# A change to a kernel

A Trainium2 kernel in raw Bass. Each change is traced through the code before it is run; then its result is given, and at the end why.

## The inputs

From the reference program:

~~~python
kernel_name = 'mk_xattn_seq_d4_seqx_r4_c736e4'
~~~

The reference program's inputs, by name, type and shape:

~~~text
x: float32 [8, 512, 256]
ctx_1024: float32 [8, 512, 256]
mask_SxS_fc0: float32 [512, 512]
L0_xattn_ln1_g: float32 [256]
L0_xattn_ln1_b: float32 [256]
L0_xattn_attn_qkv_w: float32 [768, 256]
L0_xattn_attn_qkv_b: float32 [768]
L0_xattn_attn_proj_w: float32 [256, 256]
L0_xattn_attn_proj_b: float32 [256]
L0_xattn_ln2_g: float32 [256]
L0_xattn_ln2_b: float32 [256]
L0_xattn_q_w: float32 [256, 256]
L0_xattn_q_b: float32 [256]
L0_xattn_k_w: float32 [256, 256]
L0_xattn_k_b: float32 [256]
L0_xattn_v_w: float32 [256, 256]
L0_xattn_v_b: float32 [256]
L0_xattn_ca_proj_w: float32 [256, 256]
L0_xattn_ca_proj_b: float32 [256]
L0_xattn_ln3_g: float32 [256]
L0_xattn_ln3_b: float32 [256]
L0_xattn_fc_w: float32 [1024, 256]
L0_xattn_fc_b: float32 [1024]
L0_xattn_proj_w: float32 [256, 1024]
L0_xattn_proj_b: float32 [256]
L1_xattn_Wq: float32 [256, 256]
L1_xattn_bq: float32 [256]
L1_xattn_Wk: float32 [256, 256]
L1_xattn_bk: float32 [256]
L1_xattn_Wv: float32 [256, 256]
L1_xattn_bv: float32 [256]
L1_xattn_Wo: float32 [256, 256]
L1_xattn_bo: float32 [256]
L1_xattn_ln_gamma: float32 [256]
L1_xattn_ln_beta: float32 [256]
L2_xattn_attn_ln_w: float32 [256]
L2_xattn_attn_ln_b: float32 [256]
L2_xattn_q_w: float32 [256, 256]
L2_xattn_q_b: float32 [256]
L2_xattn_k_w: float32 [256, 256]
L2_xattn_v_w: float32 [256, 256]
L2_xattn_v_b: float32 [256]
L2_xattn_o_w: float32 [256, 256]
L2_xattn_o_b: float32 [256]
L2_xattn_cross_ln_w: float32 [256]
L2_xattn_cross_ln_b: float32 [256]
L2_xattn_cq_w: float32 [256, 256]
L2_xattn_cq_b: float32 [256]
L2_xattn_ck_w: float32 [256, 256]
L2_xattn_cv_w: float32 [256, 256]
L2_xattn_cv_b: float32 [256]
L2_xattn_co_w: float32 [256, 256]
L2_xattn_co_b: float32 [256]
L2_xattn_mlp_ln_w: float32 [256]
L2_xattn_mlp_ln_b: float32 [256]
L2_xattn_fc1_w: float32 [1024, 256]
L2_xattn_fc1_b: float32 [1024]
L2_xattn_fc2_w: float32 [256, 1024]
L2_xattn_fc2_b: float32 [256]
L3_xattn_ln_g: float32 [256]
L3_xattn_ln_b: float32 [256]
L3_xattn_wq: float32 [256, 1024]
L3_xattn_bq: float32 [1024]
L3_xattn_wkv: float32 [256, 2048]
L3_xattn_bkv: float32 [2048]
L3_xattn_wo: float32 [1024, 256]
L3_xattn_bo: float32 [256]
~~~

## The kernel

This version passes the check below. Parts that the changes do not touch are left out, as marked.

~~~python
from contextlib import ExitStack
import numpy as np
import concourse.bass as bass
from concourse import mybir
F32 = mybir.dt.float32
F32R = mybir.dt.float32r
BF16 = mybir.dt.bfloat16
ALU = mybir.AluOpType
ACT = mybir.ActivationFunctionType
AX = mybir.AxisListType
P = 128
NB = 8
S = 512
E = 256
NT = S // P
NC = E // P
H = 16
HD = E // H
HS = 64
# ... lines 20 to 24 left out
ATTN = {SELF0: (False, True, False), CROSS0: (True, False, False), CROSS1: (True, False, False),
# ... lines 26 to 29 left out
UNITS = 2 * NB
G = 4
# ... lines 32 to 39 left out
N_COLS = 92
R_V, R_O = 0, 5
N_ROWS = 13
C_ID, C_MQ, C_MK = 0, P, 2 * P
BASE = 1
WCOLS = 4096
def program(nc, x_in, ctx_in, ctx_rows_in, masks_in, shapes_in, cols_in, rows_in, wts, out):
    es = ExitStack()
    with es:
# ... lines 49 to 57 left out
        stk = sb("stk", [P, 32, S], F32R)
        hi = sb("hi", [P, 2, S], F32R)
        lo = sb("lo", [P, 2, S], F32R)
# ... lines 61 to 65 left out
        hT = sb("hT", [P, NC, S])
        mrows = sb("mrows", [P, S])
        few = sb("few", [P, 2, 32])
        spread = nc.dram_tensor("spread", (2, 2 * G, S), F32, kind="Internal").ap()
# ... lines 70 to 113 left out
        LA = pb("LA")
        LB = pb("LB")
        LBt = LB[:, :].rearrange("p (t n) -> p t n", t=2)
# ... lines 117 to 137 left out
        la_full, la_free = sem("la_full"), sem("la_free")
        hi_done, wq_scaled = sem("hi_done"), sem("wq_scaled")
        stack_in = [[sem(f"stack_in{g}_{kind}") for kind in "kq"] for g in range(2)]
# ... lines 141 to 145 left out
        st_full, st_masked, ex_done = sem("st_full"), sem("st_masked"), sem("ex_done")
# ... lines 147 to 151 left out
        op_full, op_evac, x_done = sem("op_full"), sem("op_evac"), sem("x_done")
# ... lines 153 to 163 left out
        def wait(eng, s, v):
            if not isinstance(v, int) or v > 0:
                eng.wait_ge(s, v)
        QUANT_STEPS = 18
        JOINED = (CROSS0, SELF2, CROSS2)
        SCALED = {s: n + 1 for n, s in enumerate([*ATTN, SELF3])}
        def waits(eng, *pairs, apart=False):
            pairs = [(s, v if isinstance(v, int) else eng.to_reg(v)) for s, v in pairs]
            if apart and any(not isinstance(v, int) for _, v in pairs):
                eng.wait_ge(pool_ready, 1)
            for s, v in pairs:
                wait(eng, s, v)
# ... lines 176 to 178 left out
        def addmask_of(s):
            return ATTN[s][2]
        def xt(b, t, n=1):
            return X[:, bass.ds(NT * b + t, n), :]
        def wq(s, m):
            return W[s % 2][:, 512 * m:512 * m + 512].rearrange("p (c o) -> p c o", c=NC)
        def stages(u):
            return dict(a=u < UNITS - 2, m=-1 <= u < UNITS - 1, b=0 <= u < UNITS, tail=u >= 1, op=u >= 2)
        def run_slots(eng, s, slot):
            for u in range(0 if s in JOINED else -2, UNITS if s + 1 in JOINED else UNITS + 1):
                on = stages(u)
                if s in JOINED and u == 0:
                    on.update(tail=True, op=True)
                if s + 1 in JOINED and u >= UNITS - 2:
                    on.update(a=True, m=True)
                slot(u, u % 4, u // 2, (u // 2 + 1) // 2, on)
        def a_of(s, u, b):
            return (s + 1, b + 1 - NB) if isinstance(u, int) and u >= UNITS - 2 else (s, b + 1)
        def m_of(s, u):
# ... lines 198 to 204 stand in the diff
            names = [(name, c) for name in ("tc", "tx") for c in range(NC)] if bs < 0 else []
            if more:
                names += [("kq", n) for n in range(4)] + [("v", 0)]
            if turn:
                names += [(TURNS[r], 0)]
            if more:
                names += [("v", 1)]
            if turn:
                names += [(TURNS[r], 1)]
            return names + ([("o", 0)] if bs >= 1 else [])
        JOB_NO = {}
        for place in [(-1, R3 - 1)] + [(bs, r) for bs in range(NB + 1) for r in range(R3)]:
# ... lines 217 to 220 left out
        class Unit3:
            def __init__(self, bs, r, k=0):
                self.bs, self.r, self.k = bs, r, k
                self.b, self.v = bs + 2 * k, R3 * bs + r + 2 * R3 * k
                self.static = isinstance(k, int)
                self.on = 0 <= bs < NB
                self.more = (bs, r) in [(-1, R3 - 1)] or (self.on and R3 * bs + r + 1 < UNITS3)
                self.tail = R3 * bs + r >= 1
# ... lines 229 to 251 left out
        def _(sp):
            def load_weights(s):
                n = WCOLS if s in MLP_NO else WCOLS // 2
                sp.dma_start(W[s % 2][:, 0:n], wts[s]).then_inc(w_in[s], 16)
                if s in ATTN_NO:
                    r = R_V + ATTN_NO[s]
                    sp.dma_start(brow[:, s % 2, 0, :], rows_in[r:r + 1, :].broadcast_to([P, E])).then_inc(brow_in[s % 2], 16)
                load_output_bias(s)
            def load_output_bias(s):
                r = R_O + s
                sp.dma_start(brow[:, s % 2, 1, :], rows_in[r:r + 1, :].broadcast_to([P, E])).then_inc(brow_in[s % 2], 16)
            sp.dma_start(X[:, 0:NT, :], x_in[:, 0:NT, :]).then_inc(x_loaded, 16)
            sp.dma_start(cols[:, :], cols_in).then_inc(consts_in, 16)
            sp.dma_start(shp, shapes_in).then_inc(consts_in, 16)
            for h in range(2):
                sp.dma_start(cols3[HS * h:HS * h + HS, :], cols_in[h:P:2, C_Q3:C_Q3 + 16]).then_inc(cols3_in, 16)
            sp.dma_start(ident[:, :], shapes_in[:, C_ID:C_ID + P]).then_inc(consts_in, 16)
            load_weights(0)
            sp.dma_start(X[:, NT:NB * NT, :], x_in[:, NT:NB * NT, :]).then_inc(x_loaded, 16)
            def load_ctx(b, par):
                sp.dma_start(ctxT[:, par, :, :], ctx_in[:, bass.ds(NC * b, NC), :]).then_inc(ctx_in_sem[par], 16)
            def attention(s):
                cross, causal, addmask = ATTN[s]
                n = ATTN_NO[s]
                def slot(u, c, b, p, on):
# ... lines 277 to 288 stand in the diff
                    if on["b"]:
# ... lines 290 to 311 stand in the diff
                    sp.dma_start(stk[lo_p:lo_p + 2, G * g:G * g + G, :].bitcast(F32),
                                 mrows[32 * g:32 * g + 2 * G, :]).then_inc(mrow_in[g], 16)
                def move(U, half, g, GBu):
                    waits(sp, (ov_evac, 2 * U + g + 1),
                          (at_ready, BASE + U - 1),
                          (op_full, BASE + 2 * GBu))
                    sp.dma_start(raw[64 * g:64 * g + 64, half, :], ovs[0:P:2, g, :]).then_inc(ov_moved[g], 16)
                    sp.dma_start(few[64 * g:64 * g + 64, half, :], ovs[1:P:32, g, :].rearrange("h (c n) -> h c n", n=32)).then_inc(ov_moved[g], 16)
                def spread_rows(U, half):
                    sp.wait_ge(recip_done, U + 1)
                    sp.dma_start(spread[half].rearrange("h (c n) -> (h c) n", n=32), few[:, half, :]).then_inc(spread_out, 16)
                def widen(U, half):
                    waits(sp, (spread_out, 16 * (U + 1)), (at_ready, BASE + U))
                    rows = spread[half].rearrange("h (a n) -> h a n", a=1).broadcast_to([2 * G, HD, S])
                    sp.dma_start(sums[:, half, :], rows).then_inc(spread_in, 16)
                if cross and s not in JOINED:
                    load_ctx(0, 0)
                    load_ctx(1, 1)
                def with_stack1(u, c, b, p, on):
                    slot(u, c, b, p, dict(on, stack1=on["m"]))
                run_slots(sp, s, with_stack1)
            def layer3(s):
                for part in (2, 3):
                    sp.dma_start(W[0][:, 2048 * (part - 2):2048 * (part - 1)],
                                 wts[s][:, 2048 * part:2048 * part + 2048]).then_inc(w3_late, 16)
                def load_ctx_rows(b):
                    sp.dma_start(XH[:, :, :], ctx_rows_in[:, bass.ds(NT * b, NT), :]).then_inc(ctx_rows_loaded, 16)
                def slot(u):
                    if u.r == 0 and u.norm_next:
                        turned = JOB_NO[-1, R3 - 1, ("tx", 1)] if u.bs == 0 else JOB_NO[u.bs - 1, 2, ("tx", 1)] + 64 * u.k
                        sp.wait_ge(job3_full, turned + 1)
                        load_ctx_rows(u.b + 1)
                    if u.r == R3 - 1 and u.out:
                        sp.wait_ge(job3_free, job3(u, "o") + 1)
                        sp.dma_start(out[:, bass.ds(NT * (u.b - 1), NT), :], xt(u.b - 1, 0, NT)).then_inc(stored, 16)
                    if u.bs == NB:
                        for t in range(NT):
                            sp.wait_ge(job3_free, JOB_NO[NB, t, ("o", 0)] + 1)
                            sp.dma_start(out[:, NT * (NB - 1) + t:NT * (NB - 1) + t + 1, :], xt(NB - 1, t)).then_inc(stored, 16)
                load_ctx_rows(0)
                run_slots3(sp, slot)
                sp.wait_ge(stored, 16 * (NB - 1 + NT))
            def load_next(s):
                wait(sp, x_done, NB * s)
                if s + 1 < SELF3:
                    load_weights(s + 1)
                elif s + 1 == SELF3:
                    sp.dma_start(qk3_raw[:, :], wts[SELF3][:, 0:WCOLS]).then_inc(w_in[SELF3], 16)
                    load_output_bias(SELF3)
                if s == CROSS1:
                    sp.dma_start(mask_q, masks_in[:, 0:NT, :]).then_inc(masks_loaded, 16)
                    sp.dma_start(mask_k, masks_in[:, NT:2 * NT, :]).then_inc(masks_loaded, 16)
# ... lines 364 to 366 left out
            sp.wait_ge(pool_ready, 1)
            for s in range(8):
                if s not in JOINED:
                    wait(sp, x_done, NB * s)
# ... lines 371 to 377 left out
        def _(pe):
            def mm(o, l, r, start=True, stop=True):
                return nc.tensor.matmul(o, l, r, start=start, stop=stop)
            def transpose_x(s, b, c, bank):
                if c == 0:
                    pe.wait_ge(xh_ready, NB * s + b + 1)
                return turn_tiles(c, bank)
# ... lines 385 to 388 left out
            def attention(s):
                n = ATTN_NO[s]
                def slot(u, c, b, p, on):
                    half, par = c % 2, c // 2
                    U, GB = UNITS * n + u, NB * n + b
                    GB1 = NB * n + b + 1
                    sa, ba = a_of(s, u, b)
                    if on["a"]:
                        cross_a = ATTN[sa][0]
                        source = ctxT[:, 1 - par] if cross_a else hT
                    se, _ = end_of(s, u, b)
                    if isinstance(u, int) and u == UNITS - 2 and on["a"]:
                        weights_ready(s + 1)
                    turned = 2 * U + (2 if on["b"] else 0) + (1 if on["m"] else 0)
                    for i in range(8):
                        g = i // 4
                        if on["m"] and i % 4 == 0:
                            for kind in range(2):
                                pe.wait_ge(stack_in[g][kind], 48 * (U + 2))
                        if on["b"] and i % 4 == 0:
                            pe.wait_ge(mrow_in[g], 16 * (U + 1))
                        for j in range(4):
                            if j % 2 == 0:
                                for jj in (j, j + 1):
                                    if on["m"]:
                                        max_tile(ATTN[m_of(s, u)][1], U + 1, 1 - half, i, jj)
                                    if on["b"]:
                                        score_tile(U, half, i, jj)
                            at = (i, j)
                            if j == (3 if ATTN[s][1] else 1) and on["b"] and i > 0:
                                values(ATTN[s][1], U, half, par, i - 1)
                            causal_e = ATTN[s - 1 if isinstance(u, int) and u == 0 and s in JOINED else s][1]
                            if at == (0, 3 if causal_e else 1) and on["tail"]:
# ... lines 422 to 447 stand in the diff
                    if c == 0:
                        job(GBj, k)
                    last = mm(LA[:, :], w[:, c, P * half:P * half + P], source[:, c, :], c == 0, c == NC - 1)
                    if c == NC - 1:
                        last.then_inc(la_full, 1)
                def project_values(GBj, w, source, j, t):
                    if t == 0:
                        job(GBj, J_V + j)
                    tok = slice(P * (2 * j + t), P * (2 * j + t) + P)
                    for c in range(NC):
                        last = mm(LAt[:, t, :], source[:, c, tok], w[:, c, :], c == 0, c == NC - 1)
                    if t == 1:
                        last.then_inc(la_full, 1)
                def max_tile(causal, U, half, i, qt):
                    step = 4 * i + qt
                    at, bank = 32 * U + step, MAXB[step % 3]
                    wait(pe, mx_red, at - (1 if step < 2 else 2))
                    lo_p, k_n = 64 * half, P * (qt + 1) if causal else S
                    q = stk[lo_p:lo_p + 3 * HD, i, P * qt:P * qt + P]
                    mm(bank[:, 0:k_n], q, stk[lo_p:lo_p + 3 * HD, 8 + i, 0:k_n]).then_inc(mx_full, 1)
                def score_tile(U, half, i, h):
                    _, causal, addmask = ATTN[s]
                    at, head, kt = 32 * U + 4 * i + h, G * (i // 4) + h, i % 4
                    wait(pe, ex_done, at - 1)
                    lo_p, q0 = 64 * half, P * kt if causal else 0
                    k = stk[lo_p:lo_p + ROWS, 8 + head, P * kt:P * kt + P]
                    last = mm(ST[h % 2][:, q0:S], k, stk[lo_p:lo_p + ROWS, head, q0:S], True,
# ... lines 475 to 478 left out
                    last.then_inc(st_full, 1)
                def values(causal, U, half, vpar, i):
                    g, kt = i // 4, i % 4
                    if kt == 0:
                        wait(pe, ov_evac, 2 * U + g)
                    pe.wait_ge(*((cleared, 8 * U + i + 1) if causal else (ex_done, 4 * (8 * U + i + 1))))
                    q0 = P * kt if causal else 0
                    for h in range(G):
# ... lines 487 to 489 left out
                def turn_max(U, half, g, ops):
                    pe.wait_ge(max_split, 2 * U + g + 1)
                    wait(pe, mt_evac, 2 * U + g)
                    wait(pe, op_evac, BASE + ops)
# ... lines 494 to 496 left out
                def project_out(so, GBo, j, t, turned):
                    if t == 0:
                        pe.wait_ge(at_ready, BASE + 2 * (GBo + 1))
                        wait(pe, mt_evac, turned)
                        wait(pe, op_evac, BASE + 2 * GBo + j)
# ... lines 502 to 504 left out
                    if t == 1:
                        last.then_inc(op_full, 1)
                run_slots(pe, s, slot)
            def mlp(s):
# ... lines 509 to 511 left out
                def turn(b):
                    MB = NB * m + b
                    for c, bank in enumerate((LA, LB)):
                        wait(pe, ml_evac, 2 * (MB - 1) + c + 1)
                        transpose_x(s, b, c, bank).then_inc(ml_full, 1)
                def batch(b, more):
                    MB = NB * m + b
                    pe.wait_ge(ml_evac, 2 * (MB + 1))
                    for f in range(NF):
                        wait(pe, gelu_done, NF * MB + f - 3)
# ... lines 522 to 527 left out
                    for j in range(2):
                        wait(pe, pr_evac, 2 * (MB - 1) + j + 1)
# ... lines 530 to 539 left out
            def layer3(s):
# ... lines 541 to 580 left out
                def scores(u, t):
                    pair, qt, T = t // NT, t % NT, u.step(t)
                    k_n, tok = P * (qt + 1), slice(P * qt, P * qt + P)
                    for h in range(2):
                        if not u.static or T >= 2:
                            pe.wait_ge(ex3_done, 2 * T - 3 + h)
                        rows = slice(HS * h, HS * h + HS)
                        q, k = (QK[rows, u.r % 2, pair, kind, :] for kind in (1, 0))
                        mm(S3[h][t % 2][:, 0:k_n], q[:, tok], k[:, 0:k_n]).then_inc(sc3_full, 1)
                def turn(u, t):
                    qt, T = t % NT, u.step(t)
                    for h in range(2):
                        pe.wait_ge(nm3_done, 2 * T + h + 1)
                        wait(pe, tp3_evac[h], T)
# ... lines 595 to 598 left out
                def values(u, pair):
# ... lines 600 to 602 left out
                    wait(pe, at3_done, Q)
# ... lines 604 to 609 left out
                def free_bank(n):
                    wait(pe, job3_free, n)
                def project(u, n):
                    free_bank(job3(u, "kq", n))
                    kind, bl = n % 2, 2 * ((u.r + 1) % R3) + n // 2
                    even = (u.bs + (u.r + 1) // R3) % 2
                    w, source = ((w_k, cT3[even]), (w_q, hT3[even]))[kind]
                    for c in range(NC):
                        last = mm(JOB3[:, :], w[:, c, P * bl:P * bl + P], source[:, c, :], c == 0, c == NC - 1)
                    last.then_inc(job3_full, 1)
                def project_values(u, j):
                    free_bank(job3(u, "v", j))
                    rv, even = (u.r + 1) % R3, (u.bs + (u.r + 1) // R3) % 2
                    for t in range(2):
                        tok = slice(P * (2 * j + t), P * (2 * j + t) + P)
                        for c in range(NC):
                            last = mm(JOB3t[:, t, :], cT3[even][:, c, tok], w_v[:, c, E * rv:E * rv + E], c == 0, c == NC - 1)
                    last.then_inc(job3_full, 1)
                def turn_batch(u, name, c, N):
                    if c == 0:
                        pe.wait_ge(xh_ready, N + 1)
# ... lines 631 to 654 left out
            for s in range(8):
                if s not in JOINED:
                    wait(pe, x_done, NB * s)
                    pe.wait_ge(w_in[s], 16)
                if s in ATTN:
                    if s == CROSS1:
                        pe.wait_ge(quant, 4)
                        pe.wait_ge(ones_set, 1)
                        mm(LA[:, 0:4], ones, qabs[:, :]).then_inc(quant_pe, 1)
                        pe.wait_ge(quant, QUANT_STEPS)
                    if s not in JOINED:
# ... lines 666 to 674 left out
        def _(act):
# ... lines 676 to 678 left out
            def attention(s):
                cross, causal, addmask = ATTN[s]
                n = ATTN_NO[s]
                def slot(u, c, b, p, on):
                    half, U, GB1 = c % 2, UNITS * n + u, NB * n + b + 1
                    sa, _ = a_of(s, u, b)
                    for i in range(8):
                        for h in range(G):
                            if on["b"]:
                                exp_tile(u, U, i, h)
                            at = (i, h)
                            causal_e = ATTN[s - 1 if isinstance(u, int) and u == 0 and s in JOINED else s][1]
                            if at == ((1, 0) if causal_e else (0, 2)) and on["tail"]:
# ... lines 692 to 707 stand in the diff
                        wait(act, stack_in[g][kind], 48 * (U + 2))
                    at = (C_K, C_Q)[kind] + 2 * ATTN_NO[sa] + half
                    nc.scalar.activation(hi[:, kind, :], LA[:, :], ACT.Identity, bias=cols[:, at:at + 1]).then_inc(hi_done, 1)
                def product_out(U, g):
                    act.wait_ge(pv_done, 8 * U + 4 * (g + 1))
                    wait(act, ov_moved[g], 32 * U)
                    nc.scalar.activation(ovs[:, g, :], OUT[:, :], ACT.Copy).then_inc(ov_evac, 1)
                def exp_tile(u, U, i, h):
                    at, q0 = 32 * U + 4 * i + h, P * (i % 4) if causal else 0
                    if h == 0:
                        wait(act, pv_done, 8 * U + i - 1)
                    if addmask and h not in MASKED_BY_PE:
                        act.wait_ge(st_masked, 8 * u + i + 1)
                    else:
                        act.wait_ge(st_full, at + 1)
                    nc.scalar.activation(Pr[:, i % 2, h, q0:S], ST[h % 2][:, q0:S], ACT.Exp).then_inc(ex_done, 1)
                def rows_out(U, g):
                    act.wait_ge(mt_full, 2 * U + g + 1)
                    wait(act, mrow_in[g], 16 * U)
                    nc.scalar.activation(mrows[32 * g:32 * g + 2 * G, :], LB[0:2 * G, :], ACT.Copy).then_inc(mt_evac, 1)
                run_slots(act, s, slot)
            def mlp(s):
                m = MLP_NO[s]
                def turned(b):
                    for c, bank in enumerate((LA, LB)):
                        act.wait_ge(ml_full, 2 * (NB * m + b) + c + 1)
                        nc.scalar.activation(hT[:, c, :], bank[:, :], ACT.Identity, **scale_shift(s, c)).then_inc(ml_evac, 1)
# ... lines 735 to 747 left out
            def layer3(s):
# ... lines 749 to 777 left out
                def projected(u, n):
                    act.wait_ge(job3_full, job3(u, "kq", n) + 1)
                    kind, bl = n % 2, 2 * ((u.r + 1) % R3) + n // 2
# ... lines 781 to 783 left out
                def turned_out(u, t):
                    pair, qt, T = t // NT, t % NT, u.step(t)
                    act.wait_ge(tp3_full, 2 * T + 1)
                    if qt == 0:
                        wait(act, pv3_done, 2 * u.v + pair - 1)
# ... lines 789 to 802 left out
            for s in range(8):
                if s not in JOINED:
                    wait(act, x_done, NB * s)
                if s in ATTN:
# ... lines 807 to 812 left out
        def _(dve):
            def statistics(N, rows, t):
                if t == 0:
                    wait(dve, ln_mv, NT * N)
                nc.vector.bn_stats(st6[:, t, :], rows).then_inc(ln_stats, 1)
            def combine(N):
                waits(dve, (xh_ready, N), apart=True)
                for t in range(NT):
                    waits(dve, (ln_stats, NT * N + t + 1), apart=True)
                    nc.vector.bn_aggr(mv[:, t, :], st6[:, t, :]).then_inc(ln_mv, 1)
            def layer_norm(N, tile):
                for t in range(NT):
                    statistics(N, tile(t), t)
                combine(N)
            def layer_norm_x(N, b):
                layer_norm(N, lambda t: xt(b, t))
            def add_to_x(b, j, bank, done):
                nc.vector.tensor_tensor(xt(b, 2 * j, 2), bank, xt(b, 2 * j, 2), ALU.add).then_inc(done, 1)
            def attention(s):
                cross, causal, addmask = ATTN[s]
                n = ATTN_NO[s]
                def slot(u, c, b, p, on):
                    half, par = c % 2, c // 2
# ... lines 836 to 842 stand in the diff
                            wait(dve, max_split, 2 * (U + 1) - 3 + i // 4)
                        for j in range(4):
                            if on["m"]:
                                max_tile(m_of(s, u), U + 1, 1 - half, i, j)
# ... lines 847 to 867 stand in the diff
                    waits(dve, (mx_full, at + 1), apart=addmask or causal)
                    bank, m = MAXB[(4 * i + qt) % 3], mx[:, half, i // 4, qt, i % 4:i % 4 + 1]
                    if addmask:
                        nc.vector.tensor_tensor_reduce(bank[:, :], bank[:, :], mask_q[:, qt, :], 1.0, -3.0e38,
                                                       ALU.add, ALU.max, m).then_inc(mx_red, 1)
                    elif causal:
                        k_n = P * (qt + 1)
                        nc.vector.tensor_tensor_reduce(bank[:, 0:k_n], bank[:, 0:k_n], later0[:, S - k_n:S], 1.0, -3.0e38,
                                                       ALU.add, ALU.max, m).then_inc(mx_red, 1)
                    else:
                        nc.vector.tensor_reduce(m, bank[:, :], AX.X, ALU.max).then_inc(mx_red, 1)
                def add_mask(u, U, i, h):
                    at = 32 * U + 4 * i + h
                    dve.wait_ge(st_full, at + 1)
# ... lines 882 to 887 left out
                def low_part(sa, U, half, kind):
                    dve.wait_ge(hi_done, 2 * (U + 2) + kind + 1)
                    at = (C_K, C_Q)[kind] + 2 * ATTN_NO[sa] + half
                    nc.vector.scalar_tensor_tensor(lo[:, kind, :], LA[:, :], cols[:, at:at + 1], hi[:, kind, :].bitcast(F32),
                                                   ALU.add, ALU.subtract).then_inc(la_free, 1)
                def values_out(sa, GBj, vpar, j):
                    dve.wait_ge(la_full, JOBS * GBj + J_V + j + 1)
                    to = Vh[:, vpar, 2 * j:2 * j + 2, :, :].rearrange("p t h (d two) -> p t h d two", two=2)[:, :, :, :, 0]
                    bias = brow[:, sa % 2, 0:1, :].rearrange("p t (h d) -> p t h d", h=H).broadcast_to([P, 2, H, HD])
                    nc.vector.tensor_tensor(to, LAt[:, :, :].rearrange("p t (h d) -> p t h d", h=H), bias, ALU.add).then_inc(la_free, 1)
# ... lines 898 to 921 left out
            def quantize():
# ... lines 923 to 929 left out
                nc.vector.tensor_scalar(gam, LA[:, 0:4], 1.0 / (E * E), None, ALU.mult).then_inc(quant, 1)
# ... lines 931 to 946 left out
            def layer3(s):
# ... lines 948 to 980 left out
                def smallest(u, t):
                    qt, T = t % NT, u.step(t)
                    k_n = P * (qt + 1)
                    for h in range(2):
                        waits(dve, (sc3_full, 2 * T + h + 1), apart=True)
# ... lines 986 to 992 left out
                def turned_out(u, t):
                    pair, qt, T = t // NT, t % NT, u.step(t)
                    dve.wait_ge(tp3_full, 2 * T + 2)
                    if qt == 0:
                        wait(dve, pv3_done, 2 * u.v + pair - 1)
# ... lines 998 to 1000 left out
                def values_out(u, j):
                    if j == 0 and u.on:
                        wait(dve, pv3_done, 2 * u.v)
                    dve.wait_ge(job3_full, job3(u, "v", j) + 1)
                    nc.vector.tensor_copy(V3[:, (u.r + 1) % 2, 2 * j:2 * j + 2, :], JOB3t[:, :, :]).then_inc(job3_free, 1)
# ... lines 1006 to 1026 left out
            for n, done in enumerate((op_full, op_evac, at_ready)):
                nc.vector.memset(qst[:, n:n + 1], 0.0).then_inc(done, BASE)
# ... lines 1029 to 1045 left out
            for s in range(8):
                if s not in JOINED:
                    wait(dve, x_done, NB * s)
# ... lines 1049 to 1060 left out
        def _(pool):
            def layer_norm(N, rows, turned=None, turned_at=0):
                rows_scale(N)
                rows_centre(N, rows, turned, turned_at)
                rows_times(N)
            def rows_scale(N):
                waits(pool, (ln_mv, NT * (N + 1)),
                      (xh_ready, N), apart=True)
                nc.gpsimd.tensor_scalar(rstd[:, 0, :], mv[:, :, 1], EPS, None, ALU.add).then_inc(ln_pool, 1)
                pool.wait_ge(ln_pool, 3 * N + 1)
                nc.gpsimd.tensor_tensor(rstd[:, 1, :], rstd[:, 0, :], mhalf[:, :], ALU.pow).then_inc(ln_pool, 1)
            def rows_centre(N, rows, turned=None, turned_at=0):
                pool.wait_ge(ln_pool, 3 * N + 2)
                if turned is not None:
                    wait(pool, turned, turned_at)
                nc.gpsimd.tensor_tensor(XH[:, :, :], rows, mv[:, :, 0:1].broadcast_to([P, NT, E]),
                                        ALU.subtract).then_inc(ln_pool, 1)
            def rows_times(N):
                pool.wait_ge(ln_pool, 3 * N + 3)
                nc.gpsimd.tensor_tensor(XH[:, :, :], XH[:, :, :], rstd[:, 1, :].rearrange("p (t a) -> p t a", a=1).broadcast_to([P, NT, E]),
                                        ALU.mult).then_inc(xh_ready, 1)
            def add_bias(s, b):
                bias = brow[:, s % 2, 1:2, :].broadcast_to([P, NT, E])
                nc.gpsimd.tensor_tensor(xt(b, 0, NT), xt(b, 0, NT), bias, ALU.add).then_inc(x_done, 1)
            def split_max(half, g, hi_sem, lo_sem, at):
                nc.gpsimd.tensor_copy(mhl[:, half, g, :, 0:G], mx[:, half, g, :, :]).then_inc(hi_sem, 1)
                pool.wait_ge(hi_sem, at + 1)
                nc.gpsimd.tensor_tensor(mhl[:, half, g, :, G:2 * G], mx[:, half, g, :, :],
                                        mhl[:, half, g, :, 0:G].bitcast(F32), ALU.subtract).then_inc(lo_sem, 1)
            def attention(s):
                n = ATTN_NO[s]
                causal = ATTN[s][1]
# ... lines 1093 to 1125 stand in the diff
                    add_bias(*end_of(s, u, b))
                def clear(U, i):
                    waits(pool, (ex_done, 4 * (8 * U + i + 1)), apart=True)
                    q0 = P * (i % 4)
                    tile = Pr[:, i % 2, :, q0:q0 + P]
                    nc.gpsimd.affine_select(tile, tile, [[0, G], [1, P]], ALU.is_ge, 0.0, 0, -1).then_inc(cleared, 1)
                def maxima(U, half, g):
                    waits(pool, (mx_red, 32 * U + 16 * (g + 1)),
                          (mt_full, 2 * (U - 2) + g + 1), apart=True)
                    split_max(half, g, max_hi, max_split, 2 * U + g)
                run_slots(pool, s, slot)
            def mlp(s):
                m = MLP_NO[s]
                def batch(b, more):
                    if more:
                        layer_norm(NB * s + b + 1, xt(b + 1, 0, NT), ml_full, 2 * (NB * m + b + 1))
                    pool.wait_ge(pr_evac, 2 * (NB * m + b + 1))
                    add_bias(s, b)
                layer_norm(NB * s, xt(0, 0, NT))
# ... lines 1145 to 1148 left out
            def layer3(s):
                def slot(u):
                    for t in range(STEPS3):
                        if t >= 1 and u.on:
                            normalize(u, t - 1)
                        if t == 0 and u.tail:
# ... lines 1155 to 1159 left out
                def normalize(u, t):
                    qt, T = t % NT, u.step(t)
                    k_n = P * (qt + 1)
                    waits(pool, (inv3_done, T + 1), apart=True)
# ... lines 1164 to 1166 left out
                def norm_part(u, t):
                    N = norm3(u.b + 1, u.r - 1)
# ... lines 1169 to 1177 left out
                def add_bias(b):
                    bias = brow[:, s % 2, 1:2, :].broadcast_to([P, NT, E])
                    nc.gpsimd.tensor_tensor(xt(b, 0, NT), xt(b, 0, NT), bias, ALU.add).then_inc(xb3_done, 1)
# ... lines 1181 to 1188 left out
            for half in range(2):
                lo_p = 64 * half + 32
                pool.wait_ge(pool_init, half + 1)
                nc.gpsimd.memset(stk[lo_p:lo_p + 32, 8:16, :].bitcast(F32), -1.0).then_inc(pool_init, 1)
# ... lines 1193 to 1196 left out
            nc.gpsimd.tensor_scalar(cols[:, C_Q:C_Q + 10], cols[:, C_Q:C_Q + 10], HD ** -0.5, None, ALU.mult).then_inc(pool_init, 1)
# ... lines 1198 to 1203 left out
            for s in range(8):
                if s not in JOINED:
                    wait(pool, x_done, NB * s)
# ... lines 1207 to 1235 left out
def kernel(**inputs):
# ... lines 1237 to 1241 left out
    weights, cols, rows = [None] * 8, np.zeros((P, N_COLS), np.float32), np.zeros((N_ROWS, E), np.float32)
# ... lines 1243 to 1293 left out
~~~

## The check

Each version is built for the chip and then run in the instruction-level simulator with its race detector on. The run must end, and the outputs must be finite and agree with the reference within bounds. A version can fail by a data race, a semaphore race, a deadlock, NaN or inf, wrong values, a read of memory that it has not written, or a refusal by the build. The simulator fills memory that was never written with NaN and refuses most reads of bytes that still belong to an earlier tile.

## Change 1, to the kernel above

~~~diff
--- before.py
+++ after.py
@@ -198,7 +198,15 @@
             return s + 1 if isinstance(u, int) and u == UNITS - 1 else s
         def end_of(s, u, b):
             return (s - 1, NB - 1) if isinstance(u, int) and u == 0 else (s, b - 1)
-        J_T, J_K, J_Q, J_V, JOBS = 0, (2, 6), (3, 7), 4, 8
+        J_T, J_K, J_Q, J_V, JOBS = 0, (2, 4), (3, 5), 6, 8
+        def norm_of(s, u):
+            if u == -2:
+                return s, 0
+            if u % 2 and (u + 1 < UNITS - 2 or s + 1 in JOINED and u < UNITS):
+                return a_of(s, u + 1, (u + 1) // 2)
+            return None
+        def sums_of(s, u):
+            return u >= 3 or u == 1 and s in JOINED
         TURNS = {1: "tc", 2: "tx"}
         def jobs_of(bs, r):
             more, turn = R3 * bs + r + 1 < UNITS3, r in TURNS and 0 <= bs < NB - 1
@@ -277,12 +285,9 @@
                     half, U, GB = c % 2, UNITS * n + u, NB * n + b
                     if isinstance(u, int) and u == 1:
                         load_next(s)
-                    loads_ctx = not isinstance(u, int) or 2 <= u < UNITS - 2
-                    if cross and half == 0 and loads_ctx:
-                        sp.wait_ge(la_full, JOBS * (GB - 1) + J_K[1] + 1)
-                        load_ctx(b + 1, 1 - c // 2)
                     if on["stack1"]:
-                        stack(U + 1, 1 - half, 1, GB + half)
+                        for kind in range(2):
+                            stack(U + 1, 1 - half, 1, GB + half, kind)
                     if on["tail"]:
                         move(U - 1, 1 - half, 1, GB - 1 + half)
                         spread_rows(U - 1, 1 - half)
@@ -290,22 +295,26 @@
                         max_rows(U, half, 1)
                     if on["tail"]:
                         widen(U - 1, 1 - half)
+                    if cross and half == 0 and 0 <= b < NB - 2:
+                        sp.wait_ge(la_full, JOBS * (GB + 1))
+                        load_ctx(b + 2, c // 2)
+                    if on["a"]:
+                        stack(U + 2, half, 0, GB + 1, 0)
+                    if on["b"]:
+                        move(U, half, 0, GB)
+                    if on["a"]:
+                        stack(U + 2, half, 0, GB + 1, 1)
                     if on["m"]:
                         max_rows(U + 1, 1 - half, 0)
-                    if on["a"]:
-                        stack(U + 2, half, 0, GB + 1)
-                    if on["b"]:
-                        move(U, half, 0, GB)
-                def stack(U, half, g, GBj):
-                    free = (st_full, 32 * (U - 2) + 16 * (g + 1))
-                    for kind, parts in ((0, (hi, lo, hi)), (1, (hi, hi, lo))):
-                        parts_in = (la_free, JOBS * GBj + (J_K, J_Q)[kind][half] + 1)
-                        waits(sp, *([free, parts_in] if kind == 0 else [parts_in]))
-                        at = (8 if kind == 0 else 0) + G * g
-                        for r, part in enumerate(parts):
-                            lo_p = 64 * half + HD * r
-                            sp.dma_start(stk[lo_p:lo_p + HD, at:at + G, :].bitcast(F32),
-                                         part[64 * g:64 * g + 64, kind, :].bitcast(F32)).then_inc(stack_in[g][kind], 16)
+                def stack(U, half, g, GBj, kind):
+                    if kind == 0:
+                        wait(sp, st_full, 32 * (U - 2) + 16 * (g + 1))
+                    sp.wait_ge(la_free, JOBS * GBj + (J_K, J_Q)[kind][half] + 1)
+                    at = (8 if kind == 0 else 0) + G * g
+                    for r, part in enumerate(((hi, lo, hi), (hi, hi, lo))[kind]):
+                        lo_p = 64 * half + HD * r
+                        sp.dma_start(stk[lo_p:lo_p + HD, at:at + G, :].bitcast(F32),
+                                     part[64 * g:64 * g + 64, kind, :].bitcast(F32)).then_inc(stack_in[g][kind], 16)
                 def max_rows(U, half, g):
                     sp.wait_ge(mt_evac, 2 * U + g + 1)
                     lo_p = 64 * half + 3 * HD
@@ -422,26 +431,26 @@
                                 values(causal_e, U - 1, 1 - half, par if half else 1 - par, 7)
                             if at == (2, 0) and on["b"]:
                                 turn_max(U, half, 1, 2 * (GB - 1 + half))
-                            if at == (4, 2) and on["m"]:
+                            if at == (5, 2) and on["m"]:
                                 turn_max(U + 1, 1 - half, 0, 2 * (GB - 1 + half))
                             if half == 0 and on["op"] and at in ((6, 2), (6, 3)):
                                 project_out(se, GB - 1, 0, j - 2, turned)
                             if half == 0 and on["op"] and at in ((7, 2), (7, 3)):
                                 project_out(se, GB - 1, 1, j - 2, turned)
                             if on["a"]:
-                                if half == 0 and at in ((2, 3), (3, 3)):
-                                    job(GB1, J_T + i - 2)
-                                    transpose_x(sa, ba, i - 2, LA).then_inc(la_full, 1)
-                                if at in (((4, 2), (4, 3)) if half == 0 else ((2, 2), (3, 2))):
-                                    c = at[1] - 2 if half == 0 else i - 2
-                                    if cross_a and c == 0:
+                                if half == 0 and at in ((0, 2), (1, 2)):
+                                    job(GB1, J_T + i)
+                                    transpose_x(sa, ba, i, LA).then_inc(la_full, 1)
+                                k_at = 2 if half == 0 else 0
+                                if at in ((k_at, 2), (k_at + 1, 2)):
+                                    if cross_a and i == k_at:
                                         pa = p if sa == s else 0
                                         pe.wait_ge(ctx_in_sem[1 - par], 16 * (4 * CROSS_NO[sa] + pa + 1))
-                                    project(GB1, J_K[half], wq(sa, 1), half, source, c)
-                                if at in (((5, 2), (5, 3)) if half == 0 else ((4, 3), (5, 2))):
-                                    project(GB1, J_Q[half], wq(sa, 0), half, hT, i - 4 if half else j - 2)
-                                if half == 1 and at in ((0, 2), (0, 3), (1, 2), (1, 3)):
-                                    project_values(GB1, wq(sa, 2), source, i, j - 2)
+                                    project(GB1, J_K[half], wq(sa, 1), half, source, i - k_at)
+                                if at in ((k_at + 2, 2), (k_at + 3, 2)):
+                                    project(GB1, J_Q[half], wq(sa, 0), half, hT, i - k_at - 2)
+                                if half == 1 and i >= 4 and j == 2:
+                                    project_values(GB1, wq(sa, 2), source, (i - 4) // 2, i % 2)
                 def job(GBj, k):
                     wait(pe, la_free, JOBS * GBj + k)
                 def project(GBj, k, w, half, source, c):
@@ -692,16 +701,16 @@
                                 product_out(U - 1, 1)
                             if at == (2, 1) and on["b"]:
                                 rows_out(U, 1)
-                            if at == (4, 3) and on["m"]:
+                            if at == (5, 3) and on["m"]:
                                 rows_out(U + 1, 0)
                             if at == ((5, 0) if causal else (4, 2)) and on["b"]:
                                 product_out(U, 0)
-                            if half == 0 and at in ((3, 0), (4, 0)) and on["a"]:
-                                c = i - 3
+                            if half == 0 and at in ((1, 0), (2, 0)) and on["a"]:
+                                c = i - 1
                                 act.wait_ge(la_full, JOBS * GB1 + J_T + c + 1)
                                 nc.scalar.activation(hT[:, c, :], LA[:, :], ACT.Identity, **scale_shift(sa, c)).then_inc(la_free, 1)
-                            if at in (((5, 1), (6, 1)) if half == 0 else ((3, 3), (5, 3))) and on["a"]:
-                                high_part(sa, U, GB1, half, i - 5 if half == 0 else (i - 3) // 2)
+                            if at in (((4, 0), (6, 0)) if half == 0 else ((2, 1), (4, 0))) and on["a"]:
+                                high_part(sa, U, GB1, half, (i - 4) // 2 if half == 0 else (i - 2) // 2)
                 def high_part(sa, U, GBj, half, kind):
                     act.wait_ge(la_full, JOBS * GBj + (J_K, J_Q)[kind][half] + 1)
                     for g in range(2):
@@ -836,7 +845,8 @@
                     U, GB = UNITS * n + u, NB * n + b
                     sa, ba = a_of(s, u, b)
                     se, be = end_of(s, u, b)
-                    if isinstance(u, int) and u == UNITS - 2 and on["a"]:
+                    norm = norm_of(s, u)
+                    if u == UNITS - 2 and on["a"]:
                         prepare(s + 1)
                     for i in range(8):
                         if on["m"] and i % 4 == 0:
@@ -847,21 +857,28 @@
                             if on["b"] and addmask and j not in MASKED_BY_PE:
                                 add_mask(u, U, i, j)
                             at = (i, j)
-                            if i == 0 and half == 0 and on["a"]:
-                                if j == 0 and sa > 0:
-                                    wait(dve, x_done, NB * (sa - 1) + ba + 1)
-                                statistics(NB * sa + ba, xt(ba, j), j)
-                            if at == (1, 0) and half == 0 and on["a"]:
-                                combine(NB * sa + ba)
+                            if i == 0 and norm is not None:
+                                sn, bn = norm
+                                if j == 0 and sn > 0:
+                                    wait(dve, x_done, NB * (sn - 1) + bn + 1)
+                                statistics(NB * sn + bn, xt(bn, j), j)
+                            if at == (1, 0) and norm is not None:
+                                combine(NB * sn + bn)
                             if at == (1, 3) and on["tail"]:
                                 invert(U, 1 - half)
-                            if at in (((5, 2), (6, 2)) if half == 0 else ((4, 0), (6, 0))) and on["a"]:
-                                low_part(sa, U, half, i - 5 if half == 0 else (i - 4) // 2)
-                            if at in ((7, 0), (7, 3)) and half == 0 and on["op"]:
-                                dve.wait_ge(op_full, BASE + 2 * (GB - 1) + (1 if j == 0 else 2))
-                                add_to_x(be, 0 if j == 0 else 1, LBt, op_evac)
-                            if at in ((1, 1), (2, 1)) and half == 1 and on["a"]:
-                                values_out(sa, GB + 1, 1 - par, i - 1)
+                            if at in (((4, 1), (6, 1)) if half == 0 else ((2, 2), (4, 1))) and on["a"]:
+                                low_part(sa, U, half, (i - 4) // 2 if half == 0 else (i - 2) // 2)
+                            if half == 0 and on["op"] and at == (7, 1):
+                                output_sum(se, be, GB, 0)
+                            if half == 0 and on["op"] and at == (7, 3) and u == UNITS:
+                                output_sum(se, be, GB, 1)
+                            if half == 1 and at == (0, 1) and sums_of(s, u):
+                                output_sum(*end_of(s, u - 1, b), GB, 1)
+                            if at in ((6, 0), (7, 3)) and half == 1 and on["a"]:
+                                values_out(sa, GB + 1, 1 - par, i - 6)
+                def output_sum(se, be, GB, part):
+                    dve.wait_ge(op_full, BASE + 2 * (GB - 1) + part + 1)
+                    add_to_x(be, part, LBt, op_evac)
                 def max_tile(sm, U, half, i, qt):
                     _, causal, addmask = ATTN[sm]
                     at = 32 * U + 4 * i + qt
@@ -1093,33 +1110,43 @@
                 def slot(u, c, b, p, on):
                     half = c % 2
                     U, GB = UNITS * n + u, NB * n + b
-                    first = isinstance(u, int) and u == 0
-                    if on["tail"] and ATTN[s - 1 if first else s][1]:
+                    norm = norm_of(s, u)
+                    if norm is not None:
+                        N, rows = NB * norm[0] + norm[1], xt(norm[1], 0, NT)
+                    clears = causal and on["b"]
+                    if on["tail"] and ATTN[s - 1 if u == 0 else s][1]:
                         clear(U - 1, 7)
                     if on["b"]:
                         maxima(U, half, 1)
-                    if causal and on["b"]:
+                    if clears:
                         clear(U, 0)
-                    if half == 0 and on["a"]:
-                        sa, ba = a_of(s, u, b)
-                        layer_norm(NB * sa + ba, xt(ba, 0, NT), la_full, JOBS * GB + 2)
-                    if causal and half == 1 and (not isinstance(u, int) or u >= 3):
-                        biased(u - 1, b, GB)
-                    if causal and on["b"]:
-                        for i in (1, 2, 3):
-                            clear(U, i)
+                    if norm is not None:
+                        rows_scale(N)
+                    if clears:
+                        clear(U, 1)
+                    if norm is not None:
+                        rows_centre(N, rows, la_full, JOBS * (GB + u % 2) + 2)
+                    if clears:
+                        clear(U, 2)
+                    if norm is not None:
+                        rows_times(N)
+                    if clears:
+                        clear(U, 3)
                     if on["m"]:
                         maxima(U + 1, 1 - half, 0)
-                    if causal and on["b"]:
+                    if clears:
                         clear(U, 4)
                     if on["tail"]:
                         pool.wait_ge(spread_in, 16 * U)
                         nc.gpsimd.tensor_tensor(raw[:, 1 - half, :], raw[:, 1 - half, :], sums[:, 1 - half, :],
                                                 ALU.mult).then_inc(at_ready, 1)
-                    if causal and on["b"]:
-                        for i in (5, 6):
-                            clear(U, i)
-                    if half == 0 and on["op"] and not causal:
+                    if clears:
+                        clear(U, 5)
+                    if half == 1 and sums_of(s, u):
+                        biased(u - 1, b, GB)
+                    if clears:
+                        clear(U, 6)
+                    if u == UNITS:
                         biased(u, b, GB)
                 def biased(u, b, GB):
                     pool.wait_ge(op_evac, BASE + 2 * GB)
~~~

### Trace

1. The diff, hunk by hunk.
- Job table: `J_K, J_Q, J_V` become (2,4), (3,5), 6, with `JOBS` still 8. `norm_of` and `sums_of` are new.
- SP slot: the ctx prefetch moves and loads `b + 2` into `ctxT[c // 2]`. `stack` takes `kind`, and `move(U, half, 0, GB)` goes between the two kinds.
- PE slot: `turn_max` moves to (5,2). T, K, Q and V jobs on bank LA get new places.
- ACT slot: `rows_out` moves to (5,3), and the hT and `high_part` places move.
- DVE slot: statistics and combine move to odd units. `low_part` and `values_out` move. Output sum part 1 moves to the next odd unit at (0,1).
- DVE `output_sum` is a new helper on LB, `op_full` and `op_evac`.
- Pool slot: the layer norm is split between clears. `biased` moves to odd units, after the `at_ready` product, or to `u == UNITS`.

2. Do the LA job numbers match PE order? Even unit: T at (0,2) and (1,2) are jobs 0 and 1; K at (2,2),(3,2) is job 2; Q at (4,2),(5,2) is job 3. Odd unit: K at (0,2),(1,2) is 4; Q at (2,2),(3,2) is 5; V at i = 4,5 is 6 and at i = 6,7 is 7. Each frees once: ACT for T, `low_part` for K and Q, `values_out` for V. `job` waits `la_free` at `JOBS * GBj + k`, so every writer of LA follows the previous reader.

3. Does the norm cover every batch? u = -2 gives (s,0); u = -1 gives `a_of(s, 0, 0)` = (s,1); u = 11 gives (s,7). With s+1 joined, u = 13 gives `a_of(s, 14, 7)` = (s+1,0) and u = 15 gives (s+1,1). The joined stage starts at u = 0 and transposes batch 1 there, so `xh_ready` gets N in order.

4. Is XH overwritten under a transpose? `rows_centre` waits `la_full` for `JOBS * (GB + u % 2) + 2`. At u = -1 of stage 0, GB = -1, so the value is 2: both transposes of batch 0. At u = 5, GB = 2 gives 26, and the batch transposed in u = 4 has GB1 = 3, whose T jobs end at 26. That wait closes it.

5. ctxT: at u = 0, SP waits `la_full` 8 × (GB + 1), all jobs of the batch GB, then overwrites the half that batch used. Batches 0 and 1 come from `load_ctx(0, 0)` and `load_ctx(1, 1)` for an unjoined stage; the preload of a joined one is in the omitted lines and is untouched.

6. Vh: V1 of the next batch is written by DVE at (7,3). When a following A part exists, PE's `job(GB1, J_T)` at (0,2) waits `la_free` 8·GB1, before the first `values(…, 0)` at i = 1. At u = 14 without an A part, `max_tile` waits on `mx_red` of DVE tiles issued after that write; the Trainium skill calls VectorE strict FIFO.

7. LB: at an odd unit `turn_max(U, half, 1, 2 * GB)` at (2,0) waits `op_evac` BASE + 2·GB. DVE's part 1 now comes at (0,1) of that same odd unit and gives exactly that count. In an even unit `turn_max` at (5,2) precedes `project_out` at (6,2), which waits `mt_evac`. Part 1 of `project_out` waits for `op_evac` of part 0, which DVE supplies at (7,1); the tiles DVE needs up to there are issued by PE at (7,0). No cycle on this bank.

8. Who now raises `x_done` for the last batch of a stage followed by a joined one? The earlier stage ends at u = 15, so `if u == UNITS: biased(u, b, GB)` is never reached there. In the joined stage `sums_of(s, 1)` is true, so Pool runs `biased(0, b, GB)` in slot u = 1; `end_of(s, 0, b)` is (s-1, 7). The resulting `x_done` is NB·s. The removed `if half == 0 and on["op"] and not causal` used to do this in slot 0.

9. Who waits for that count? SP slot u = 1 begins with `load_next(s)`, whose first line is `wait(sp, x_done, NB * s)`. For the joined stage CROSS0 following SELF0, with n = 1, this is a nonzero value, 8 if the stage index is 1. Question: can Pool get to `biased` while SP stands there?

10. Pool slot u = 1 has, before `biased`, the block under `on["tail"]`: `pool.wait_ge(spread_in, 16 * U)`. U = 16 + 1 = 17, so 272 is needed. `spread_in` gains 16 per `widen`. SP's slot 0 of CROSS0 ran `widen(U - 1)` with U - 1 = 15, total 256. The seventeenth comes from `widen(16, …)` in SP slot u = 1, after `load_next(s)`, the group-1 stack, `move(U - 1, …)` and `spread_rows`. SP issues its stream in program order, so this DMA is not issued while `wait_ge(x_done, NB * s)` is pending.

11. Is another source possible? `x_done` in this range is raised by `add_bias` in Pool, one per batch; only seven batches of SELF0 have ended by slot u = 15 (`biased` at u = 3, 5, …, 15). The startup memsets, such as those that raise `op_full`, `op_evac` and `at_ready`, do not raise `x_done`. The wait in the stage loop is skipped for joined stages, but the one inside `load_next` is unconditional for s > 0. In SELF0 itself the value is 0 and `wait` drops it, so the run gets as far as CROSS0. The cycle is: SP needs `x_done` NB·s; Pool's `biased` needs `spread_in` 272; that needs SP past `load_next`.

12. Before this, is there a race in SELF0? `high_part` still waits both groups of `stack_in` before rewriting hi; `low_part` follows `hi_done`; SP reads the parts after `la_free`. `move(U, half, 0, GB)` between the two kinds keeps its `ov_evac`, `at_ready` and `op_full` waits. Nothing open was found there.

13. Weighing: the job renumbering, norm and bank moves hold. Delaying the last batch's bias to Pool's u = 1, behind the product that needs SP's `widen` of that same slot, closes a circular wait on every schedule at the first joined stage. The forecast is a hang at slot 1 of CROSS0.

Verdict before the run: it deadlocks (chance of passing: 3 in 100).

### Result

The version deadlocked.

~~~text
DeadlockException: Deadlock detected!
simulate(): machine quiescent with 53 timeline(s) still parked — deadlock:
  core 0 I-26923: parked on SemWait { wait: SyncWait { sync_type: semaphore, id: 132, ant_name: Some("stack_in1_k"), wait_mode: sem_ge_imm, wait_value: Some(912), wait_reg: None }, receive_overhead_ns: 8 }
  core 0 I-36789: parked on SemWait { wait: SyncWait { sync_type: semaphore, id: 150, ant_name: Some("ov_moved1"), wait_mode: sem_ge_imm, wait_value: Some(544), wait_reg: None }, receive_overhead_ns: 7 }
[cut]
~~~

## Trying a fix

Steps 9 to 11 found it. `stack_in1_k` 912 is 48 * 19 and `ov_moved1` 544 is 32 * 17: both need SP's slot u = 1 of CROSS0, behind `load_next(s)`. The message is cut. That wait must follow this slot's `widen`; the slot's end suffices.

~~~diff
--- before.py
+++ after.py
@@ -284,6 +284,4 @@
                 def slot(u, c, b, p, on):
                     half, U, GB = c % 2, UNITS * n + u, NB * n + b
-                    if isinstance(u, int) and u == 1:
-                        load_next(s)
                     if on["stack1"]:
                         for kind in range(2):
@@ -307,4 +305,6 @@
                     if on["m"]:
                         max_rows(U + 1, 1 - half, 0)
+                    if isinstance(u, int) and u == 1:
+                        load_next(s)
                 def stack(U, half, g, GBj, kind):
                     if kind == 0:
~~~

SP now issues the group-1 stack, `move`, `spread_rows` and `widen` before asking for `x_done`, so `spread_in` reaches 272 and Pool reaches `biased`. None of the slot's other waits needs that count, and a causal `clear(U, 5)` needs nothing from SP's next slot. The weights stay guarded by the same wait. The risk is a later fault the hang hid, or an order that left-out preload lines relied on. Chance of passing: 82 in 100.

The patched version passed the check.

The run bears out the circle: with `load_next(s)` at the slot's end, the version passes in the simulator, and it was not run on a chip. The patch cures the fault and keeps the whole change. It gives up only the earlier issue of the next loads, in every attention stage. "That wait must follow this slot's `widen`" is too strict: it holds only while `biased` stays where the change put it. Moving `biased` ahead of both `maxima(U + 1, 1 - half, 0)` and the product in Pool's slot could also break the circle (not run).

## Why change 1 failed

What decides is program order within one stream. The Trainium skill's DMA page says that a DMA's semaphore wait is held on the issuing sequencer before dispatch, so a parked SP issues none of the transfers behind the wait. Before the change, `biased` ran in Pool's slot 0, whose product needed only widens that SP had already issued. A chip would hang too (not run).

The trace in hindsight. The forecast was right, and by the real cause. Steps 8 to 11 decided it, and they hold. The runs agree with step 11 that no other source raises `x_done` in time. Step 10 names `spread_in` as Pool's obstacle; Pool likely parks earlier, at `maxima`, if DVE stands at `invert`, but those lines are left out and the circle through SP is the same. Step 5 left the joined stage's ctx preload to omitted lines. Step 12's closure of SELF0 agrees with the patched version, which keeps those lines.

To carry over. When work that raises a semaphore moves later in its stream, find each engine that waits for that count and check that its wait does not precede, in its own stream, anything that the moved work needs, directly or through other engines. Include the stage joins, where the first and last units differ.
